# A change to a kernel

A Trainium2 kernel in Tile. Each change is traced through the code before it is run; then its result is given, and at the end why.

## The inputs

From the reference program:

~~~python
kernel_name = 'mk_adj_preln_d2_adj_256_fd6e89'
def setup_inputs(seed: int = 0):
    np.random.seed(seed)
    _w = jnp.asarray
    def _rec_inputs():
        import jax
        import jax.numpy as jnp
        _gk = jax.random.key(seed)
        x = -0.0002928 + 1 * jax.random.normal(jax.random.fold_in(_gk, 1), (16, 1024, 256), jnp.float32)
        _a = jax.random.bernoulli(jax.random.fold_in(_gk, 2), 0.0078125, (1024, 1024))
        _a = jnp.logical_or(_a, jnp.swapaxes(_a, -1, -2))
        _a = jnp.logical_or(_a, jnp.eye(1024, dtype=bool))
        _af = _a.astype(jnp.float32)
        _af = _af * jax.random.uniform(jax.random.fold_in(_gk, 3), (1024, 1024), jnp.float32, 0.05, 5.06092)
        adj = _af
        return x, adj
    x, adj = _rec_inputs()
    def _L0_gnn_setup():
        import jax, jax.numpy as jnp
        import numpy as np
        HEADS = 4
        key = jax.random.key(seed)
        k1, k2, k3 = jax.random.split(key, 3)
        B, N, C = (16, 1024, 256)
        x = jax.random.normal(k1, (B, N, C), dtype=jnp.float32)
        para = jnp.ones((1, C, 32, 32), dtype=jnp.float32)
        adj = jax.random.normal(k2, (N, N), dtype=jnp.float32)
        kv_w = jax.random.normal(k3, (C, 2 * C), dtype=jnp.float32) * 0.02
        return {'x': x, 'para': para, 'adj': adj, 'kv_w': kv_w}
    _L0_gnn_all = _L0_gnn_setup()
    _L0_gnn_in = {k: v for k, v in _L0_gnn_all.items() if k in ('para', 'kv_w', )}
    del _L0_gnn_all
    def _L1_gnn_setup():
        import jax, jax.numpy as jnp
        import numpy as np
        EPS = 1e-05
        def _batchnorm(x, gamma, beta):
            mu = jnp.mean(x, axis=0)
            var = jnp.var(x, axis=0)
            return (x - mu) * jax.lax.rsqrt(var + EPS) * gamma + beta
        key = jax.random.key(seed)
        ks = jax.random.split(key, 4)
        b, n, d, h, o = (32, 2048, 256, 512, 256)
        features = jax.random.normal(ks[0], (b, n, d), dtype=jnp.float32)
        A = jax.random.uniform(ks[1], (n, n), dtype=jnp.float32)
        lim1 = float(np.sqrt(6.0 / (d + h)))
        W1 = jax.random.uniform(ks[2], (h, d), minval=-lim1, maxval=lim1, dtype=jnp.float32)
        b1 = jnp.zeros((h,), jnp.float32)
        lim2 = float(np.sqrt(6.0 / (h + o)))
        W2 = jax.random.uniform(ks[3], (o, h), minval=-lim2, maxval=lim2, dtype=jnp.float32)
        b2 = jnp.zeros((o,), jnp.float32)
        g1 = jnp.ones((h,), jnp.float32)
        be1 = jnp.zeros((h,), jnp.float32)
        g2 = jnp.ones((o,), jnp.float32)
        be2 = jnp.zeros((o,), jnp.float32)
        return {'features': features, 'A': A, 'W1': W1, 'b1': b1, 'g1': g1, 'be1': be1, 'W2': W2, 'b2': b2, 'g2': g2, 'be2': be2}
    _L1_gnn_all = _L1_gnn_setup()
    _L1_gnn_in = {k: v for k, v in _L1_gnn_all.items() if k in ('W1', 'b1', 'g1', 'be1', 'W2', 'b2', 'g2', 'be2', )}
    del _L1_gnn_all
    return {
        "x": x,
        "adj": adj,
        "L0_gnn_para": _L0_gnn_in["para"],
        "L0_gnn_kv_w": _L0_gnn_in["kv_w"],
        "L1_gnn_W1": _L1_gnn_in["W1"],
        "L1_gnn_b1": _L1_gnn_in["b1"],
        "L1_gnn_g1": _L1_gnn_in["g1"],
        "L1_gnn_be1": _L1_gnn_in["be1"],
        "L1_gnn_W2": _L1_gnn_in["W2"],
        "L1_gnn_b2": _L1_gnn_in["b2"],
        "L1_gnn_g2": _L1_gnn_in["g2"],
        "L1_gnn_be2": _L1_gnn_in["be2"],
    }
~~~

## The kernel

This version passes the check below. Parts that the changes do not touch are left out, as marked.

~~~python
import math
from contextlib import ExitStack
import concourse.bass as bass
import concourse.tile as tile
from concourse import mybir
from concourse.bass import ts
from concourse.masks import make_identity
from concourse._compat import with_exitstack
F32 = mybir.dt.float32
AF = mybir.ActivationFunctionType
ALU = mybir.AluOpType
AX = mybir.AxisListType
PSUM = bass.MemoryType.PSUM
DRAM = bass.MemoryType.DRAM
P = 128
# ... lines 16 to 33 left out
    W2: bass.AP,
    b2: bass.AP,
    g2: bass.AP,
    be2: bass.AP,
    out: bass.AP,
    flag: bass.AP,
):
    nc = tc.nc
    B, N, C = x.shape
    HD = C // HEADS
    F1 = W1.shape[0]
    NC = N // P
    CC = C // P
# ... lines 47 to 53 stand in the diff
    ps_s = ctx.enter_context(tc.tile_pool(name="fps_s", bufs=3, space=PSUM))
# ... lines 55 to 60 stand in the diff
    make_identity(nc, ident)
    ones = const.tile([P, 32], F32, tag="ones", name="f_ones")
    nc.vector.memset(ones, 1.0)
    mhalf = const.tile([P, NC], F32, tag="mhalf", name="f_mhalf")
    nc.vector.memset(mhalf, -0.5)
    def column(src, n, name):
        t = const.tile([P, n], F32, tag=name, name=f"f_{name}")
        nc.gpsimd.dma_start(t, src.rearrange("(f p) -> p f", p=P))
        return t
    b1_t, g1_t, be1_t = column(b1, FC, "b1"), column(g1, FC, "g1"), column(be1, FC, "be1")
    b2_t, g2_t, be2_t = column(b2, CC, "b2"), column(g2, CC, "g2"), column(be2, CC, "be2")
    lasting = ctx.enter_context(tc.tile_pool(name="flasting", bufs=1))
    LASTING = ["z"] * 6 + ["w2n", "w2T"]
    st1 = const.tile([P, FC, TT, 6], F32, tag="st1", name="f_st1")
    rec = const.tile([P, B, NC, HEADS], F32, tag="rec", name="f_rec")
    def batchnorm_affine(st, n, gamma, beta, name, offset=None):
# ... lines 77 to 80 left out
        nc.vector.tensor_scalar_add(var, mv[:, :, 1], EPS)
        rstd = const.tile([P, n], F32, tag=f"{name}_rstd", name=f"f_{name}_rstd")
        nc.gpsimd.tensor_tensor(rstd, var, mhalf[:, :n], ALU.pow)
        s = const.tile([P, n], F32, tag=f"{name}_s", name=f"f_{name}_s")
        nc.vector.tensor_mul(s, rstd, gamma)
        if offset is not None:
            nc.vector.tensor_add(mv[:, :, 0], mv[:, :, 0], offset)
        ms = const.tile([P, n], F32, tag=f"{name}_ms", name=f"f_{name}_ms")
        nc.vector.tensor_mul(ms, mv[:, :, 0], s)
        t = const.tile([P, n], F32, tag=f"{name}_t", name=f"f_{name}_t")
        nc.vector.tensor_sub(t, beta, ms)
        return s, t
    with ExitStack() as stage:
# ... lines 94 to 101 stand in the diff
            nc.sync.dma_start(xt, x[b].rearrange("(c p) d -> p c d", p=P))
            return xt
        xs = {0: load_x(0)}
        adj_t = []
        for c in range(NC):
            t = lasting.tile(
                [P, N], F32, tag=LASTING[c], name=f"f_adj_{c}", bufs=6 if c < 6 else 1
            )
            nc.sync.dma_start(t, adj[ts(c, P), :])
            adj_t.append(t)
        kvw_t = big.tile([P, CC, 2 * C], F32, tag="kvw", name="f_kvw")
        nc.sync.dma_start(kvw_t, kv_w.rearrange("(c p) d -> p c d", p=P))
        xs[1] = load_x(1)
        para_v = para.rearrange("o (c p) h w -> p (o c) (h w)", p=P)
        class Norm:
# ... lines 117 to 133 left out
            def relu(self, c0, c1):
                if c0 == 0:
# ... lines 136 to 138 left out
                    self.h = two.tile([P, NC, C], F32, tag="h", name=f"f_h_{self.name}")
                for c in range(c0, c1):
                    nc.scalar.activation(
                        self.h[:, c, :],
                        self.xt[:, c, :],
                        AF.Relu,
                        bias=self.shift[:, c : c + 1],
                        scale=self.rstd[:, c : c + 1],
                        accum_out=None if self.sums is None else self.sums[:, c : c + 1],
                    )
        norms, hs, sums_of, cols, rows, ws = {}, {}, {}, {}, {}, {}
        def prepare_start(b):
            sums_of[b] = small.tile([P, NC], F32, tag="sums", name=f"f_sums_{b}")
            norms[b] = Norm(xs[b], f"a{b}", sums_of[b])
            norms[b].stats(0, NC)
            norms[b].invert()
# ... lines 155 to 171 stand in the diff
                w, rows[b], AF.Tanh, bias=cols[b][:, c : c + 1], scale=0.5 / C
            )
            bits = w.bitcast(I32)
            nc.vector.tensor_scalar(bits, bits, 0x7FFFFFFF, None, ALU.bitwise_and)
            nc.vector.scalar_tensor_tensor(w, w, 1.0, adj_t[c], ALU.subtract, ALU.mult)
            ws[b, c] = w
        def turn_h(b, d):
            ps = ps_s.tile([P, NC, P], F32, tag="s", name=f"f_hps_{b}_{d}")
            for c in range(NC):
                nc.tensor.transpose(ps[:, c, :], hs[b][:, c, ts(d, P)], ident)
            t = w4.tile([P, N], F32, tag="w4", name=f"f_hT_{b}_{d}")
            nc.vector.tensor_copy(t, ps.rearrange("p c q -> p (c q)"))
            return t
        def graph(b, between):
            gps = [ps_s.tile([P, N], F32, tag="s", name=f"f_gps_{b}_{d}") for d in range(CC)]
            hT = [None, None]
            for c in range(NC):
                for step in between.get(c, ()):
                    step()
                w = ws.pop((b, c))
                for d in range(CC):
                    for g in range(NH):
# ... lines 194 to 202 left out
            for step in between.get(NC, ()):
                step()
            para_t = []
            for d in range(CC):
                t = w4.tile([P, N], F32, tag="w4", name=f"f_para_{b}_{d}")
                nc.sync.dma_start(t, para_v[:, d, :])
                para_t.append(t)
            kT = big.tile([P, CC, N], F32, tag="kT", name=f"f_kT_{b}")
            qT = big.tile([P, CC, N], F32, tag="qT", name=f"f_qT_{b}")
            v = big.tile([P, NC, C], F32, tag="v", name=f"f_v_{b}")
            for d in range(CC):
                ps = ps_s.tile([P, N], F32, tag="s", name=f"f_kps_{b}_{d}")
                for g in range(NH):
# ... lines 216 to 223 left out
                nc.scalar.copy(kT[:, d, :], ps)
                nc.vector.tensor_mul(qT[:, d, :], gps[d], para_t[d])
                nc.scalar.activation(qT[:, d, :], qT[:, d, :], AF.Relu, scale=-SCALE)
            for c4 in range(0, NC, 4):
                ps = ps_s.tile([P, 4, C], F32, tag="s", name=f"f_vps_{b}_{c4}")
                for i in range(4):
                    for e in range(CC):
                        nc.tensor.matmul(
                            ps[:, i, :],
                            hT[e][:, ts(c4 + i, P)],
                            kvw_t[:, e, C : 2 * C],
                            start=(e == 0),
                            stop=(e == CC - 1),
                        )
                nc.scalar.copy(v[:, c4 : c4 + 4, :], ps)
# ... lines 239 to 250 stand in the diff
                        nc.tensor.matmul(
                            ps[:, e, :],
                            kT[rows_e, pair, ts(m, P)],
                            qT[rows_e, pair, ts(g, 512)],
                            start=True,
                            stop=True,
                        )
                    p = pp.tile([P, 2, 512], F32, tag="p", name=f"f_p_{b}_{s}_{m}")
                    nc.scalar.activation(p, ps, AF.Exp)
                    p_of[s, m] = p
                    if m == 1:
                        acc = pp.tile(
                            [P, 2, 512], F32, tag="acc", name=f"f_acc_{b}_{s}", bufs=2
                        )
                        nc.vector.tensor_add(acc, p_of[s, 0], p)
# ... lines 266 to 277 stand in the diff
                            o_of[s][e * HD : (e + 1) * HD, :],
                            v[:, m, ts(2 * pair + e, HD)],
                            p[:, e, :],
# ... lines 281 to 290 stand in the diff
                def denominators():
                    ps = ps_t.tile([P, 512], F32, tag="t", name=f"f_sps_{b}_{g}")
                    for pair in range(HEADS // 2):
                        acc = acc_of.pop(2 * g + pair)
                        for e in range(2):
                            hd = 2 * pair + e
                            nc.tensor.matmul(
                                ps[32 * hd : 32 * hd + 32, :],
                                ones,
                                acc[:, e, :],
                                start=True,
                                stop=True,
                            )
                    t = half.tile([P, 512], F32, tag="half", name=f"f_sums_{b}_{g}")
                    nc.scalar.copy(t, ps)
                    kept["sums"] = t
                def invert():
                    ps = ps_t.tile([P, 4, P], F32, tag="t", name=f"f_stps_{b}_{g}")
                    for j in range(4):
                        nc.tensor.transpose(ps[:, j, :], kept["sums"][:, ts(j, P)], ident)
# ... lines 311 to 314 left out
                def add(j2):
                    c = 4 * g + j2
                    ps = ps_t.tile([P, 2, C], F32, tag="t", name=f"f_ops_{b}_{c}")
                    for j in range(2):
                        for pair in range(HEADS // 2):
                            nc.tensor.transpose(
                                ps[:, j, ts(pair, P)],
                                oT_of[2 * g + pair][:, ts(j2 + j, P)],
                                ident,
                            )
                    t = half.tile([P, 2 * HEADS, HD], F32, tag="half", name=f"f_att_{b}_{c}")
                    nc.vector.tensor_mul(
                        t,
                        ps.rearrange("p j (h d) -> p (j h) d", d=HD),
                        rec[:, b, c : c + 2, :]
                        .rearrange("p j h -> p (j h)")
                        .unsqueeze(2)
                        .to_broadcast([P, 2 * HEADS, HD]),
                    )
                    here = xt[:, c : c + 2, :].rearrange("p j c -> p (j c)")
# ... lines 335 to 351 stand in the diff
            return ahatT[:, KH * k : KH * (k + 1), ts(j, 512)]
        def third_tiles(b, k):
            return [
                pp.tile([P, 2, 512], F32, tag="p", name=f"f_t{k}_{b}_{i}") for i in range(KH // 2)
            ]
        def make_thirds(b):
            made = [third_tiles(b, k) for k in range(3)]
            for i in range(KH // 2):
                at = slice(2 * i, 2 * i + 2)
                b11, b12 = block(0, 0)[:, at, :], block(0, 1)[:, at, :]
                b21, b22 = block(1, 0)[:, at, :], block(1, 1)[:, at, :]
                nc.vector.tensor_sub(made[1][i], b22, b12)
# ... lines 364 to 376 left out
        def linear1(b, h1, thirds, between):
            def a(i, k):
                return h1[:, KH * k : KH * (k + 1), ts(i, P)]
            def pair_of_sums(n):
                return pp.tile([P, 2, KH, P], F32, tag="acc", name=f"f_hs{n}_{b}", bufs=2)
# ... lines 382 to 387 left out
            def product(ps, left, right):
                for m in range(KH):
                    nc.tensor.matmul(
                        ps,
                        left[:, m, :],
                        right(m),
                        start=(m == 0),
                        stop=(m == KH - 1),
                    )
            def new(n):
                return ps_s.tile([P, 512], F32, tag="s", name=f"f_aps{n}_{b}")
            def resident(k, j):
                return lambda m: block(k, j)[:, m, :]
            def third(k):
                return lambda m: thirds[k][m // 2][:, m % 2, :]
            def kept(n):
                return half.tile([P, 512], F32, tag="half", name=f"f_u{n}_{b}")
            agg = [
                w4.tile([P, CC, 512], F32, tag="w4", name=f"f_aggT_{b}_{g}") for g in range(NH)
            ]
            m1 = new(1)
            product(m1, a(0, 0), resident(0, 0))
            u1 = kept(1)
            nc.scalar.copy(u1, m1)
            m2 = new(2)
            product(m2, a(0, 1), resident(1, 0))
            nc.vector.tensor_add(agg[0][:, 0, :], u1, m2)
            m6 = new(6)
# ... lines 416 to 426 stand in the diff
            nc.vector.tensor_add(u2, u2, m5)
            m4 = new(4)
            product(m4, a(1, 1), third(2))
            nc.vector.tensor_sub(agg[0][:, 1, :], u3, m4)
# ... lines 431 to 437 stand in the diff
                ps = ps_s.tile([P, 2, 512], F32, tag="s", name=f"f_zps_{t}_{f2}")
                z = w4.tile([P, 2, 512], F32, tag="w4", name=f"f_z1_{t}_{f2}")
                for i in range(2):
                    f = f2 + i
                    for d in range(CC):
                        nc.tensor.matmul(
                            ps[:, i, :],
                            w1T[:, d, ts(f, P)],
                            aggT[:, d, :],
                            start=(d == 0),
                            stop=(d == CC - 1),
# ... lines 449 to 470 stand in the diff
            if b < B:
                xs[b] = load_x(b)
        ahatT = big.tile([P, NC, N], F32, tag="ahatT", name="f_ahatT")
        deg = small.tile([P, NC], F32, tag="deg", name="f_deg", bufs=1)
        rsum = small.tile([P, NC], F32, tag="rsum", name="f_rsum", bufs=1)
        diag = small.tile([P, NC], F32, tag="diag", name="f_diag", bufs=1)
        dinv = small.tile([P, NC], F32, tag="dinv", name="f_dinv", bufs=1)
        drow = []
        def turn_adj(i, copy):
            ps = ps_s.tile([P, NC, P], F32, tag="s", name=f"f_adjps_{i}")
            for m in range(NC):
                nc.tensor.transpose(ps[:, m, :], adj_t[i][:, ts(m, P)], ident)
            copy(ahatT[:, :, ts(i, P)], ps)
        def unused(name):
            return pp.tile([P, N], F32, tag="p", name=f"f_unused_{name}")
# ... lines 486 to 504 left out
        def roots_row():
            t = pp.tile([P, N], F32, tag="p", name="f_drow")
            ps = ps_s.tile([P, NC, P], F32, tag="s", name="f_drowps")
            for c in range(NC):
                nc.tensor.transpose(ps[:, c, :], dinv[:, c : c + 1].to_broadcast([P, P]), ident)
            nc.scalar.copy(t, ps.rearrange("p c q -> p (c q)"))
            drow.append(t)
# ... lines 512 to 521 left out
        with tc.manual_schedule(engines={ENG.PE, ENG.Activation, ENG.DVE, ENG.Pool}):
            prepare_start(0)
            for i in range(2):
                turn_adj(i, nc.scalar.copy)
            prepare_end(0)
            for i in range(2, 4):
                turn_adj(i, nc.vector.tensor_copy)
            prepare_row(0)
            weights(0, 0)
            for i in range(4, 6):
                turn_adj(i, nc.vector.tensor_copy)
            weights(0, 1)
            w1n = w4.tile([P, FC, C], F32, tag="w4", name="f_w1n")
            nc.sync.dma_start(w1n, W1.rearrange("(f p) d -> p f d", p=P))
            w1T = big.tile([P, CC, F1], F32, tag="w1T", name="f_w1T")
            def turn_w1():
                nc.scalar.copy(w1T.rearrange("p d f -> p (d f)"), turned(w1n, FC, CC, "w1"))
            qkv = graph(
                0,
                {
                    0: [lambda: weights(0, 2)],
                    1: [lambda: weights(0, 3), lambda: turn_adj(6, nc.scalar.copy)],
                    2: [turn_w1, lambda: weights(0, 4), lambda: prepare_start(1)],
                    3: [lambda: weights(0, 5), lambda: turn_adj(7, nc.scalar.copy)],
                    4: [lambda: weights(0, 6), lambda: prepare_end(1)],
                    5: [lambda: weights(0, 7)],
                    7: [lambda: prepare_row(1)],
                },
            )
            diagonal()
# ... lines 552 to 559 stand in the diff
                left = attention(b, *qkv, hooks)
                def more(c):
                    return lambda: weights(b + 1, c)
                norm = Norm(xs[b], f"b{b}")
                between = {
                    0: [more(4), left[0], lambda: norm.stats(0, 4)],
                    1: [more(5), left[1]],
                    2: [left[2], more(6)],
                    3: [left[3], more(7), lambda: norm.stats(4, NC), norm.invert],
                    6: [lambda: norm.relu(0, 4)],
                    7: [lambda: norm.relu(4, NC)],
                    8: [lambda: leave(b), lambda: arrive(b + 2)],
                }
                if b == 0:
                    for m in range(NC):
                        between.setdefault(m // 2, []).append(lambda m=m: row_sums(m))
                        between[m // 2].append(lambda m=m: column_sums(m))
                    between[4] = [roots]
                    between[5] = [roots_row]
                    for m in range(NC):
                        between[5 + m // 4].append(lambda m=m: scale_adj(m))
                if b + 1 < B:
                    if 0 < b < B - 2:
                        thirds = load_thirds(b)
                    qkv = graph(b + 1, between)
                    if b == 0:
                        thirds = make_thirds(b)
                if b + 2 < B:
                    linear1_all(
# ... lines 589 to 595 stand in the diff
                    kept_h = norm.h
                else:
                    w2T = lasting.tile([P, FC, C], F32, tag="w2T", name="f_w2T")
                    def first():
                        norm.stats(0, 4)
# ... lines 601 to 606 stand in the diff
                        nc.scalar.copy(
                            w2T.rearrange("p f c -> p (f c)"), turned(w2n, CC, FC, "w2")
                        )
                        norm.relu(0, NC)
# ... lines 611 to 618 stand in the diff
        xts = {}
        def load_x1(b):
            xts[b] = io.tile([P, NC, C], F32, tag="x1", name=f"f_x1t_{b}")
            nc.sync.dma_start(xts[b], x1_d[b].rearrange("(p i) d -> p i d", i=NC))
        st2 = big.tile([P, CC, TT, 6], F32, tag="st2", name="f_st2")
        with tc.manual_schedule(engines={ENG.PE, ENG.Activation, ENG.DVE, ENG.Pool, ENG.SP}):
            s1, t1 = batchnorm_affine(st1, FC, g1_t, be1_t, "bn1")
            z2 = big.tile([P, CC, B, NC, P], F32, tag="z2", name="f_z2")
            every = rec.rearrange("p b c h -> p (b c h)")
            bad = const.tile([P, 4], F32, tag="bad", name="f_bad")
            nc.vector.tensor_reduce(bad[:, 0:1], every, AX.X, ALU.max)
            nc.vector.tensor_reduce(bad[:, 1:2], every, AX.X, ALU.min)
# ... lines 631 to 636 left out
            for t in range(TT):
                zs = []
                for f2 in range(0, FC, 2):
                    z = lasting.tile([P, 2, 512], F32, tag="z", name=f"f_z_{t}_{f2}", bufs=6)
                    nc.sync.dma_start(z, z1_d[t][:, f2 : f2 + 2, :])
                    zs.append(z)
                for f in range(FC):
                    nc.scalar.activation(
# ... lines 645 to 647 left out
                        bias=t1[:, f : f + 1],
# ... lines 649 to 653 left out
                for c in range(CC):
                    for f in range(FC):
                        nc.tensor.matmul(
# ... lines 657 to 660 left out
                            stop=(f == FC - 1),
                        )
                for c in range(CC):
                    b, g = divmod(t, NH)
                    mine = z2[:, c, b, :, ts(g, P // NH)]
# ... lines 666 to 672 left out
            for b in range(B):
                xt = xts.pop(b)
                for c in range(CC):
                    mine = z2[:, c, b, :, :].rearrange("p i q -> p (i q)")
                    nc.scalar.activation(
                        mine,
                        mine,
                        AF.Identity,
                        bias=t2[:, c : c + 1],
# ... lines 682 to 694 left out
                if b + AHEAD < B:
# ... lines 696 to 713 left out
):
    args = (x, adj, para, kv_w, W1, b1, g1, be1, W2, b2, g2, be2, out)
    pool = ctx.enter_context(tc.tile_pool(name="flag", bufs=1))
# ... lines 717 to 737 left out
):
    nc = tc.nc
    B, N, C = x.shape
    HD = C // HEADS
    F1 = W1.shape[0]
    NC = N // P
    CC = C // P
    FC = F1 // P
    NH = N // 512
    TT = B * N // 512
    SCALE = (1.0 + 1e-06) / (math.sqrt(HD) + 1e-06)
    const = ctx.enter_context(tc.tile_pool(name="const", bufs=1))
    dram = ctx.enter_context(tc.tile_pool(name="dram", bufs=1, space=DRAM))
    ps_s = ctx.enter_context(tc.tile_pool(name="ps_s", bufs=2, space=PSUM))
    ps_t = ctx.enter_context(tc.tile_pool(name="ps_t", bufs=2, space=PSUM))
    ps_o = ctx.enter_context(tc.tile_pool(name="ps_o", bufs=2, space=PSUM))
    x1_d = [dram.tile([P, NC, C], F32, tag=f"x1_{b}", name=f"x1_{b}") for b in range(B)]
    z1_d = [dram.tile([P, FC, 512], F32, tag=f"z1_{t}", name=f"z1_{t}") for t in range(TT)]
# ... lines 756 to 765 left out
    b1_t, g1_t, be1_t = column(b1, FC, "b1"), column(g1, FC, "g1"), column(be1, FC, "be1")
    b2_t, g2_t, be2_t = column(b2, CC, "b2"), column(g2, CC, "g2"), column(be2, CC, "be2")
    st1 = const.tile([P, FC, TT, 6], F32, tag="st1", name="st1")
# ... lines 769 to 783 left out
    with ExitStack() as stage:
        big = stage.enter_context(tc.tile_pool(name="big", bufs=1))
        two = stage.enter_context(tc.tile_pool(name="two", bufs=2))
        w4 = stage.enter_context(tc.tile_pool(name="w4", bufs=3))
        pp = stage.enter_context(tc.tile_pool(name="pp", bufs=8))
        ptp = stage.enter_context(tc.tile_pool(name="ptp", bufs=3))
        small = stage.enter_context(tc.tile_pool(name="small", bufs=3))
        def load_x(b):
            xt = two.tile([P, NC, C], F32, tag="x", name=f"x_{b}")
# ... lines 793 to 795 left out
        adj_t = big.tile([P, NC, N], F32, tag="adj", name="adj_t")
# ... lines 797 to 800 left out
        para_t = big.tile([P, CC, N], F32, tag="para", name="para_t")
        nc.sync.dma_start(para_t, para.rearrange("o (c p) h w -> p (o c) (h w)", p=P))
        w1n = w4.tile([P, FC, C], F32, tag="w4", name="w1n")
        nc.sync.dma_start(w1n, W1.rearrange("(f p) d -> p f d", p=P))
        w1T = big.tile([P, CC, F1], F32, tag="w1T", name="w1T")
        for d in range(CC):
            ps = ps_t.tile([P, FC, P], F32, tag="t", name=f"w1ps_{d}")
            for f in range(FC):
                nc.tensor.transpose(ps[:, f, :], w1n[:, f, ts(d, P)], ident)
            nc.vector.tensor_copy(w1T[:, d, :], ps.rearrange("p f q -> p (f q)"))
        def layernorm_relu(xt, name, sums=None):
# ... lines 812 to 823 left out
            h = two.tile([P, NC, C], F32, tag="h", name=f"h_{name}")
            for c in range(NC):
                nc.scalar.activation(
# ... lines 827 to 829 left out
                    bias=shift[:, c : c + 1],
                    scale=rstd[:, c : c + 1],
                    accum_out=None if sums is None else sums[:, c : c + 1],
                )
            return h
        def prepare(b, xt):
# ... lines 836 to 839 left out
            hT = big.tile([P, CC, N], F32, tag="hT", name=f"hT_{b}")
            for d in range(CC):
                for g in range(NH):
# ... lines 843 to 846 left out
            row = big.tile([P, N], F32, tag="row", name=f"row_{b}")
            for g in range(NH):
# ... lines 849 to 853 left out
                nc.scalar.copy(row[:, ts(g, 512)], ps)
            return h, hT, row, col
        def graph(b, h, hT, row, col):
            gps = [ps_s.tile([P, N], F32, tag="s", name=f"gps_{b}_{d}") for d in range(CC)]
            for c in range(NC):
                w = w4.tile([P, N], F32, tag="w4", name=f"w_{b}_{c}")
                nc.scalar.activation(w, row, AF.Tanh, bias=col[:, c : c + 1], scale=0.5 / C)
# ... lines 861 to 864 left out
                for d in range(CC):
                    for g in range(NH):
# ... lines 867 to 873 left out
            kT = big.tile([P, CC, N], F32, tag="kT", name=f"kT_{b}")
            for d in range(CC):
                for g in range(NH):
# ... lines 877 to 885 left out
                    nc.scalar.copy(kT[:, d, ts(g, 512)], ps)
            qT = big.tile([P, CC, N], F32, tag="qT", name=f"qT_{b}")
# ... lines 888 to 891 left out
            for c in range(0, NC, 2):
# ... lines 893 to 902 left out
                nc.scalar.copy(v[:, c : c + 2, :], ps)
            return qT, kT, v
        def scores(b, pair, quarter, j, qT, kT, group):
            c = 2 * quarter + j
            for e in range(2):
                rows = slice(e * HD, (e + 1) * HD)
                s = ps_s.tile([P, N], F32, tag="s", name=f"s_{b}_{pair}_{c}_{e}")
                for g in range(NH):
                    nc.tensor.matmul(
                        s[:, ts(g, 512)],
                        qT[rows, pair, ts(c, P)],
                        kT[rows, pair, ts(g, 512)],
                        start=True,
                        stop=True,
                    )
                i = 2 * j + e
                nc.vector.tensor_reduce(
                    group["nmax"][:, i : i + 1], s, AX.X, ALU.max, negate=True
                )
                p = pp.tile([P, N], F32, tag="p", name=f"p_{b}_{pair}_{c}_{e}")
                nc.scalar.activation(
                    p,
                    s,
                    AF.Exp,
                    bias=group["nmax"][:, i : i + 1],
                    accum_out=group["sums"][:, i : i + 1],
                )
                group["p"][i] = p
        def turn(group, m):
# ... lines 932 to 938 left out
            if m % 2:
                nc.scalar.copy(to, of)
# ... lines 941 to 943 left out
        def values(group, v, ms):
            b, pair, quarter = group["id"]
            if group["o"] is None:
                group["o"] = ps_o.tile([P, 2 * P], F32, tag="o", name=f"o_{b}_{pair}_{quarter}")
                group["pt"] = turn(group, 0)
            for m in ms:
                pt = group["pt"]
                if m + 1 < NC:
                    group["pt"] = turn(group, m + 1)
                for e in range(2):
                    nc.tensor.matmul(
                        group["o"][e * HD : (e + 1) * HD, :],
                        v[:, m, ts(2 * pair + e, HD)],
                        pt[:, e, :],
                        start=(m == 0),
                        stop=(m == NC - 1),
                    )
        def add_to_x(group, xt):
            b, pair, quarter = group["id"]
            oT = ptp.tile([P, 2 * P], F32, tag="oT", name=f"oT_{b}_{pair}_{quarter}", bufs=2)
            nc.scalar.copy(oT, group["o"])
            rec = small.tile([P, 4], F32, tag="rec", name=f"rec_{b}_{pair}_{quarter}")
            nc.vector.reciprocal(rec, group["sums"])
            ps = ps_o.tile([P, 2, P], F32, tag="o", name=f"ops_{b}_{pair}_{quarter}")
            for j in range(2):
                nc.tensor.transpose(ps[:, j, :], oT[:, ts(j, P)], ident)
# ... lines 970 to 980 left out
        def linear1(b, h1):
            for g in range(NH):
                aggT = w4.tile([P, CC, 512], F32, tag="w4", name=f"aggT_{b}_{g}")
                for d in range(CC):
                    ps = ps_t.tile([P, 512], F32, tag="t", name=f"aps_{b}_{g}_{d}")
                    for m in range(NC):
                        nc.tensor.matmul(
                            ps,
                            h1[:, m, ts(d, P)],
                            ahatT[:, m, ts(g, 512)],
                            start=(m == 0),
                            stop=(m == NC - 1),
                        )
                    nc.vector.tensor_copy(aggT[:, d, :], ps)
                t = NH * b + g
                for f2 in range(0, FC, 2):
                    z = w4.tile([P, 2, 512], F32, tag="w4", name=f"z1_{t}_{f2}")
                    for i in range(2):
                        f = f2 + i
                        ps = ps_t.tile([P, 512], F32, tag="t", name=f"zps_{t}_{f}")
                        for d in range(CC):
                            nc.tensor.matmul(
                                ps,
                                w1T[:, d, ts(f, P)],
                                aggT[:, d, :],
                                start=(d == 0),
                                stop=(d == CC - 1),
                            )
                        nc.scalar.activation(z[:, i, :], ps, AF.Identity, bias=b1_t[:, f : f + 1])
                        nc.vector.bn_stats(st1[:, f, t, :], z[:, i, :])
                    nc.gpsimd.dma_start(z1_d[t][:, f2 : f2 + 2, :], z)
        ready = prepare(0, x_next)
        ahatT = big.tile([P, NC, N], F32, tag="ahatT", name="ahatT")
# ... lines 1014 to 1016 left out
        for m in range(NC):
            for g in range(NH):
# ... lines 1019 to 1026 left out
            on = small.tile([P, P], F32, tag="on", name=f"on_{m}", bufs=1)
# ... lines 1028 to 1033 left out
        drow = w4.tile([P, N], F32, tag="w4", name="drow")
        for g in range(NH):
# ... lines 1036 to 1038 left out
                on = small.tile([P, P], F32, tag="on", name=f"on2_{c}", bufs=1)
# ... lines 1040 to 1046 left out
        h1 = None
        for b in range(B):
            xt = x_next
            if b + 1 < B:
                x_next = load_x(b + 1)
            qT, kT, v = graph(b, *ready)
            if h1 is not None:
                linear1(b - 1, h1)
            before = None
            todo = [(pair, quarter) for pair in range(HEADS // 2) for quarter in range(NC // 2)]
            for n, (pair, quarter) in enumerate(todo):
# ... lines 1058 to 1065 left out
                for j in range(2):
                    scores(b, pair, quarter, j, qT, kT, group)
                    if before is not None:
                        values(before, v, range(j * NC // 2, (j + 1) * NC // 2))
                if before is not None:
                    add_to_x(before, xt)
                before = group
                if n == len(todo) // 2 and b + 1 < B:
                    ready = prepare(b + 1, x_next)
            values(before, v, range(NC))
            add_to_x(before, xt)
            nc.gpsimd.dma_start(x1_d[b], xt)
            h1 = layernorm_relu(xt, f"b{b}")
        linear1(B - 1, h1)
    with ExitStack() as stage:
        big = stage.enter_context(tc.tile_pool(name="big2", bufs=1))
        io = stage.enter_context(tc.tile_pool(name="io", bufs=3))
        w2n = big.tile([P, CC, F1], F32, tag="w2n", name="w2n")
        nc.sync.dma_start(w2n, W2.rearrange("(c p) f -> p c f", p=P))
        w2T = big.tile([P, FC, C], F32, tag="w2T", name="w2T")
        for f2 in range(0, FC, 2):
            ps = ps_t.tile([P, 2, CC, P], F32, tag="t", name=f"w2ps_{f2}")
            for i in range(2):
                for c in range(CC):
                    nc.tensor.transpose(ps[:, i, c, :], w2n[:, c, ts(f2 + i, P)], ident)
            nc.vector.tensor_copy(
                w2T[:, f2 : f2 + 2, :].rearrange("p f c -> p (f c)"),
# ... lines 1093 to 1095 left out
        s1, t1 = batchnorm_affine(st1, FC, g1_t, be1_t, "bn1")
        z2 = big.tile([P, CC, TT, 512], F32, tag="z2", name="z2")
        for t in range(TT):
            z = io.tile([P, FC, 512], F32, tag="z", name=f"z_{t}")
            nc.sync.dma_start(z, z1_d[t])
            for f in range(FC):
                nc.scalar.activation(
                    z[:, f, :], z[:, f, :], AF.Relu, bias=t1[:, f : f + 1], scale=s1[:, f : f + 1]
                )
            for c in range(CC):
                ps = ps_t.tile([P, 512], F32, tag="t", name=f"z2ps_{t}_{c}")
                for f in range(FC):
                    nc.tensor.matmul(
                        ps, w2T[:, f, ts(c, P)], z[:, f, :], start=(f == 0), stop=(f == FC - 1)
# ... lines 1110 to 1113 left out
        for t in range(TT):
            b, g = divmod(t, NH)
            xt = io.tile([P, 4, C], F32, tag="x1", name=f"x1t_{t}")
            nc.sync.dma_start(xt, x1_d[b][:, 4 * g : 4 * g + 4, :])
            for c in range(CC):
                nc.scalar.activation(
                    z2[:, c, t, :],
                    z2[:, c, t, :],
                    AF.Identity,
                    bias=t2[:, c : c + 1],
# ... lines 1124 to 1138 left out
def kernel(**inputs):
# ... lines 1140 to 1146 left out
    for name in _INS:
        a = _np.ascontiguousarray(inputs[name])
        arrays[f"in_{name}_dram"] = a
        args.append(nc.dram_tensor(f"in_{name}_dram", a.shape, _mybir.dt.from_np(a.dtype), kind="ExternalInput").ap())
    for i, (shape, dtype) in enumerate(_OUTS):
        dt = _mybir.dt.from_np(_np.dtype(dtype))
        args.append(nc.dram_tensor(f"out_{i}_dram", shape, dt, kind="ExternalOutput").ap())
# ... lines 1154 to 1158 left out
~~~

## The check

Each version is built for the chip and then run in the instruction-level simulator with its race detector on. The run must end, and the outputs must be finite and agree with the reference within bounds. A version can fail by a data race, a semaphore race, a deadlock, NaN or inf, wrong values, a read of memory that it has not written, or a refusal by the build. The simulator fills memory that was never written with NaN and refuses most reads of bytes that still belong to an earlier tile. Tile gives a tile its slot at its first write; tiles of one tag take their slots in the order in which the code first writes them, while other ready work may be reordered; a deadlock over slots is found when the kernel is built.

## Change 1, to the kernel above

~~~diff
--- before.py
+++ after.py
@@ -47,7 +47,6 @@
     FC = F1 // P
     NH = N // 512
     TT = B * N // 512
-    G = 4
     SCALE = (1.0 + 1e-06) / (math.sqrt(HD) + 1e-06)
     const = ctx.enter_context(tc.tile_pool(name="fconst", bufs=1))
     dram = ctx.enter_context(tc.tile_pool(name="fdram", bufs=1, space=DRAM))
@@ -55,6 +54,7 @@
     ps_o = ctx.enter_context(tc.tile_pool(name="fps_o", bufs=1, space=PSUM))
     ps_t = ctx.enter_context(tc.tile_pool(name="fps_t", bufs=1, space=PSUM))
     x1_d = [dram.tile([N, C], F32, tag=f"fx1_{b}", name=f"fx1_{b}") for b in range(B)]
+    row_d = [dram.tile([N], F32, tag=f"frow_{b}", name=f"frow_{b}") for b in range(B)]
     t_d = [dram.tile([P, 4, 512], F32, tag=f"ft_{k}", name=f"ft_{k}") for k in range(3)]
     z1_d = [dram.tile([P, FC, 512], F32, tag=f"fz1_{t}", name=f"fz1_{t}") for t in range(TT)]
     ident = const.tile([P, P], F32, tag="ident", name="f_ident")
@@ -94,8 +94,8 @@
         big = stage.enter_context(tc.tile_pool(name="fbig", bufs=1))
         two = stage.enter_context(tc.tile_pool(name="ftwo", bufs=2))
         w4 = stage.enter_context(tc.tile_pool(name="fw4", bufs=5))
-        pp = stage.enter_context(tc.tile_pool(name="fpp", bufs=7))
-        half = stage.enter_context(tc.tile_pool(name="fhalf", bufs=5))
+        pp = stage.enter_context(tc.tile_pool(name="fpp", bufs=NC))
+        half = stage.enter_context(tc.tile_pool(name="fhalf", bufs=4))
         small = stage.enter_context(tc.tile_pool(name="fsmall", bufs=2))
         def load_x(b):
             xt = two.tile([P, NC, C], F32, tag="x", name=f"f_x_{b}")
@@ -155,17 +155,21 @@
         def prepare_end(b):
             norms[b].relu(0, NC)
             hs[b] = norms.pop(b).h
+        def prepare_row(b):
             cols[b] = small.tile([P, NC], F32, tag="col", name=f"f_col_{b}")
             nc.vector.tensor_scalar_mul(cols[b], sums_of[b], -0.5 / C)
-        def prepare_row(b):
             row = big.tile([P, N], F32, tag="row", name=f"f_row_{b}")
+            rows[b] = row
+            if b > 1:
+                nc.sync.dma_start(row_d[b].rearrange("(c p) -> p c", p=P), sums_of[b])
+                nc.sync.dma_start(row, row_d[b].unsqueeze(0).to_broadcast([P, N]))
+                return
             ps = ps_s.tile([P, NC, P], F32, tag="s", name=f"f_rps_{b}")
             for c in range(NC):
                 nc.tensor.transpose(
                     ps[:, c, :], sums_of[b][:, c : c + 1].to_broadcast([P, P]), ident
                 )
             nc.scalar.copy(row, ps.rearrange("p c q -> p (c q)"))
-            rows[b] = row
         def weights(b, c):
             w = w4.tile([P, N], F32, tag="w4", name=f"f_w_{b}_{c}")
             nc.scalar.activation(
@@ -239,12 +243,10 @@
             return qT, kT, v
         def attention(b, qT, kT, v, hooks):
             steps = [(g, pair) for g in range(NH) for pair in range(HEADS // 2)]
-            groups = [(s, m0) for s in range(len(steps)) for m0 in range(0, NC, G)]
             p_of, acc_of, oT_of, o_of = {}, {}, {}, {}
-            def scores(i):
-                s, m0 = groups[i]
+            def scores(s):
                 g, pair = steps[s]
-                for m in range(m0, m0 + G):
+                for m in range(NC):
                     ps = ps_s.tile([P, 2, 512], F32, tag="s", name=f"f_s_{b}_{s}_{m}")
                     for e in range(2):
                         rows_e = slice(e * HD, (e + 1) * HD)
@@ -266,12 +268,10 @@
                         acc_of[s] = acc
                     elif m > 1:
                         nc.vector.tensor_add(acc_of[s], acc_of[s], p)
-            def values(i):
-                s, m0 = groups[i]
+            def values(s):
                 g, pair = steps[s]
-                if m0 == 0:
-                    o_of[s] = ps_o.tile([P, 512], F32, tag="o", name=f"f_o_{b}_{s}")
-                for m in range(m0, m0 + G):
+                o_of[s] = ps_o.tile([P, 512], F32, tag="o", name=f"f_o_{b}_{s}")
+                for m in range(NC):
                     p = p_of.pop((s, m))
                     for e in range(2):
                         nc.tensor.matmul(
@@ -281,10 +281,9 @@
                             start=(m == 0),
                             stop=(m == NC - 1),
                         )
-                if m0 + G == NC:
-                    oT = half.tile([P, 512], F32, tag="half", name=f"f_oT_{b}_{s}")
-                    nc.scalar.copy(oT, o_of.pop(s))
-                    oT_of[s] = oT
+                oT = half.tile([P, 512], F32, tag="half", name=f"f_oT_{b}_{s}")
+                nc.scalar.copy(oT, o_of.pop(s))
+                oT_of[s] = oT
             def finish(g):
                 xt = xs[b]
                 kept = {}
@@ -335,17 +334,15 @@
                     nc.vector.tensor_add(here, here, t.rearrange("p h d -> p (h d)"))
                 return [denominators, invert, lambda: add(0), lambda: add(2)]
             first = finish(0)
-            for i in range(len(groups)):
+            for i in range(len(steps)):
                 scores(i)
                 for step in hooks.get(i, ()):
                     step()
-                if i >= 5:
-                    first[i - 4]()
-                if i > 0:
-                    values(i - 1)
-                if i == 4:
-                    first[0]()
-            values(len(groups) - 1)
+                if i >= 2:
+                    first[2 * i - 3]()
+                values(i)
+                if i in (1, 2):
+                    first[2 * i - 2]()
             return finish(1)
         KH = NC // 2
         def block(k, j):
@@ -416,11 +413,12 @@
             product(m6, s2, third(0))
             u2 = kept(2)
             nc.vector.tensor_add(u2, u1, m6)
-            between[0](agg[0])
+            between[0]()
             m7 = new(7)
             product(m7, s3, third(1))
             u3 = kept(3)
             nc.vector.tensor_add(u3, u2, m7)
+            between[1]()
             m5 = new(5)
             product(m5, s1, resident(0, 1))
             nc.vector.tensor_add(agg[1][:, 1, :], u3, m5)
@@ -431,7 +429,7 @@
             m3 = new(3)
             product(m3, s4, resident(1, 1))
             nc.vector.tensor_add(agg[1][:, 0, :], u2, m3)
-            between[1](agg[1])
+            between[2](agg)
         def linear1_out(b, g, aggT):
             t = NH * b + g
             for f2 in range(0, FC, 2):
@@ -449,22 +447,21 @@
                         )
                 for i in range(2):
                     f = f2 + i
-                    nc.scalar.activation(
-                        z[:, i, :], ps[:, i, :], AF.Identity, bias=b1_t[:, f : f + 1]
-                    )
+                    if g + 1 == NH and f2 + 2 == FC:
+                        nc.vector.tensor_scalar_add(z[:, i, :], ps[:, i, :], b1_t[:, f : f + 1])
+                    else:
+                        nc.scalar.activation(
+                            z[:, i, :], ps[:, i, :], AF.Identity, bias=b1_t[:, f : f + 1]
+                        )
                 for i in range(2):
                     nc.vector.bn_stats(st1[:, f2 + i, t, :], z[:, i, :])
                 nc.sync.dma_start(z1_d[t][:, f2 : f2 + 2, :], z)
-        def linear1_all(b, h1, thirds, after_first=lambda: None, after_second=lambda: None):
-            kept = {}
-            def first(aggT):
-                kept["agg"] = aggT
-                after_first()
-            def second(aggT):
-                linear1_out(b, 0, kept["agg"])
-                after_second()
-                linear1_out(b, 1, aggT)
-            linear1(b, h1, thirds, [first, second])
+        def linear1_all(b, h1, thirds, early, late, last):
+            def second(agg):
+                linear1_out(b, 0, agg[0])
+                last()
+                linear1_out(b, 1, agg[1])
+            linear1(b, h1, thirds, [early, late, second])
         def leave(b):
             nc.sync.dma_start(x1_d[b].rearrange("(c p) d -> p c d", p=P), xs[b])
         def arrive(b):
@@ -552,8 +549,8 @@
             for b in range(B):
                 hooks = {}
                 if b + 1 < B:
-                    at = (0, 1, 2, 4) if b else (2, 3, 4, 6)
-                    hooks = {at[c]: [lambda c=c: weights(b + 1, c)] for c in range(4)}
+                    for c in range(4):
+                        hooks.setdefault(c // 2, []).append(lambda c=c: weights(b + 1, c))
                 else:
                     w2n = lasting.tile([P, CC, F1], F32, tag="w2n", name="f_w2n")
                     nc.sync.dma_start(w2n, W2.rearrange("(c p) f -> p c f", p=P))
@@ -589,7 +586,8 @@
                         b,
                         norm.h,
                         thirds,
-                        lambda: (prepare_start(b + 2), prepare_end(b + 2)),
+                        lambda: prepare_start(b + 2),
+                        lambda: prepare_end(b + 2),
                         lambda: prepare_row(b + 2),
                     )
                 elif b + 1 < B:
@@ -601,6 +599,7 @@
                         left[1]()
                     def second():
                         left[2]()
+                    def third():
                         left[3]()
                         norm.stats(4, NC)
                         norm.invert()
@@ -611,8 +610,10 @@
                         leave(b)
                     left[0]()
                     thirds = load_thirds(b)
-                    linear1_all(b - 1, kept_h, thirds, first, second)
-                    linear1_all(b, norm.h, thirds)
+                    def nothing():
+                        pass
+                    linear1_all(b - 1, kept_h, thirds, first, second, third)
+                    linear1_all(b, norm.h, thirds, nothing, nothing, nothing)
     with ExitStack() as stage:
         big = stage.enter_context(tc.tile_pool(name="fbig2", bufs=1))
         io = stage.enter_context(tc.tile_pool(name="fio", bufs=AHEAD))
~~~

### Trace

1. The diff, hunk by hunk.
 - `G = 4` is removed.
 - `row_d`: 16 new DRAM tiles of [1024] F32.
 - `fpp` bufs 7 -> 8; `fhalf` bufs 5 -> 4.
 - `prepare_row` takes over `cols`; for b > 1 it makes `row` through DRAM instead of PE and `ps_s`.
 - `scores`/`values` handle a whole step of 8 chunks; tags `s`, `p`, `acc`, `o`, `half`.
 - The attention loop runs 4 steps, with `values(i)` in the same trip and `first[...]` re-indexed.
 - `linear1` calls `between[0]()`, a new `between[1]()` after u3, and `between[2](agg)`.
 - `linear1_out`: two bias adds per batch move to VectorE.
 - `linear1_all`: three callbacks `early, late, last`.
 - Weights hooks fall at i = 0 and 1.
 - The call for b + 2 is split over three callbacks.
 - The last batch has `first`, `second`, `third`, and `nothing` for its second call.

2. `G`: its users `groups` and `m0` are removed in the same diff, and no printed line of this function still names it. Closed.

3. Row through DRAM. The first write stores `sums_of[b]` under `"(c p) -> p c"`, so DRAM element 128c + p holds sums[p, c]. The read broadcasts [1, 1024] over 128 partitions. The PE path gave `row[:, 128c + q]` = sums[q, c], so the values agree. Is the load ordered after the store? The Trainium skill's DMA page says that two DMAs on one queue are not ordered and that a wait on the first one's completion is needed. `row_d[b]` is a tile of a Tile pool, so this read-after-write is a tracked dependency and gets that wait. `rows[b] = row` stands before the early return. Tag `row` has one slot; row b+2 is written in the `linear1` of trip b, after `graph(b + 1)` has run the last `weights(b + 1, 7)`. Closed.

4. `cols` moved later: `weights(b, 0)` needs it. For b = 0, `prepare_row(0)` stands before `weights(0, 0)`. For b = 1 it runs in `graph(0)` at step 7, before the hooks of trip 0. For later batches it runs in `last`, before the next attention. Present in time.

5. Tag `p`, 8 slots. Trip i = 0: `scores(0)` writes 8 tiles and `values(0)` reads all 8. Trip 1: the first `p` waits for matmuls of `values(0)`, which are earlier on PE. The same holds through i = 3. The thirds need 3 x 2 = 6 of 8. No cycle here.

6. Loop indices: i = 1 calls `first[0]`; i = 2 calls `first[1]`, then `first[2]`; i = 3 calls `first[3]`. Each runs once and in order. `denominators` pops acc 0 and 1, both made by the end of trip 1. Tag `acc` has 2 slots: acc_2 at i = 2 takes one after `first[0]` at i = 1. Tag `o` has one slot, and `oT` copies each out before the next. Fine.

7. Tag `half`, 4 slots, inside attention. After trip 1: oT_0, oT_1, sums = 3. Trip 2: `invert` reads sums for the last time, oT_2 makes at most 4, then att takes the slot of sums. Trip 3: `first[3]` writes the second att after the first one's add, then oT_3 follows the last reads of oT_0 and oT_1. Fits.

8. Tag `half` in middle batches. `left[0..3]` run in `graph(b + 1)`, with oT_2, oT_3, and sums or att = 3. Then `linear1` has u1, u2, u3 with callbacks that only prepare x. At most 3. Fits.

9. Tag `half` in the last batch, b = 15. Here `left` is spread over `linear1_all(b - 1, ...)`. `left[0]()` leaves oT_2, oT_3, sums. `u1 = kept(1)` is the fourth. Then `nc.vector.tensor_add(u2, u1, m6)` needs a fifth. Does this stop for ever? Sums is last read by the PE transposes of `invert`, called in `between[0]()`. On PE they follow the m6 product and need only `ps_t`, freed by the ScalarE copy in `denominators`. PE reaches them without u2, sums is released, and VectorE goes on. This place closes, though only because the two engines run apart.

10. Next in the same call: `nc.vector.tensor_add(u3, u2, m7)`. u1 is dead after u2. Live: oT_2, oT_3, u2, u3 = 4 of 4. Now the new `between[1]()` runs `late`, which is `second`: `left[2]()`, that is `add(0)`. It allocates `t = half.tile(... f_att ...)` and writes it with `nc.vector.tensor_mul`. Which of the four can be released first?
 - u2: still read by `nc.vector.tensor_add(u2, u2, m5)` and by `nc.vector.tensor_add(agg[1][:, 0, :], u2, m3)`, both after `between[1]()`.
 - u3: still read by `nc.vector.tensor_add(agg[1][:, 1, :], u3, m5)` and `nc.vector.tensor_sub(agg[0][:, 1, :], u3, m4)`, also later.
 - oT_2 and oT_3: each is read again by `left[3]()`, `add(2)`, at `ts(j2 + j, P)` = blocks 2 and 3. It runs in `third`, and its transposes write a `ps_t` tile of tag `t`, one slot, held by the `ps` of `add(0)` until that same `tensor_mul` has read it.

11. Can another engine break it, as in step 9? The readers that would free u2 and u3 are VectorE instructions, and the block opens with `tc.manual_schedule(engines={ENG.PE, ENG.Activation, ENG.DVE, ENG.Pool})`, which names DVE, so they keep the written order behind the `tensor_mul`. The Trainium skill's PSUM page also has VectorE's queue as strict FIFO. The oT slots wait on `ps_t`, which waits on the `tensor_mul`. All four slots lead back to the instruction that waits. With the former 5 slots, and with `left[2]` not called until after `linear1_out(b, 0, ...)`, this point did not arise.

12. Remaining places. `nc.vector.tensor_scalar_add(z[:, i, :], ps[:, i, :], b1_t[...])` has one PSUM tensor input, a [P, 1] scalar and an SBUF output, which is legal. The weights hooks leave 4 `w4` tiles live of 5 after attention, as the former hooks did. `fpp` grows by 4 KiB and `fhalf` shrinks by 2 KiB per partition; the total cannot be formed from the printed lines.

13. Weighing. The row through DRAM closes on the tracked tile dependency. The fault of steps 10 and 11 does not depend on timing: it stands in the order of VectorE's instructions in the last batch and on a count of 5 tiles for 4 slots. The only doubt is whether the manual schedule could let VectorE's later adds pass the `tensor_mul`; its DVE entry speaks against that. The forecast is a deadlock over slots of tag `half`, found at the build.

Verdict before the run: it deadlocks (chance of passing: 7 in 100).

### Result

The version deadlocked.

~~~text
DeadlockException: Deadlock detected!
Tile f_z_3_0_10775 (needed by I-10776, InstDMACopy from kernel.py::642) is waiting for a slot of tag 'z' of pool 'flasting' (bufs=6); all of that tag's slots are held by f_z_0_0_10712, f_z_0_2_10714, f_z_1_0_10733, f_z_1_2_10735, f_z_2_0_10754, f_z_2_2_10756.
Tile f_att_15_4_10468 (needed by I-10469, InstTensorTensor from kernel.py::325) is waiting for a slot of tag 'half' of pool 'fhalf' (bufs=4); all of that tag's slots are held by f_oT_15_2_10304, f_oT_15_3_10387, f_u2_14_10440, f_u3_14_10461.
Tile f_zps_28_0_10490 (needed by I-10492, InstMatmult from kernel.py::441) is waiting for a slot of tag 's' of pool 'fps_s' (bufs=3); all of that tag's slots are held by f_aps3_14_10484, f_aps4_14_10478, f_aps5_14_10471.
If the tiles on a line above must be live at the same time, raise bufs= for their tag or give some of them another tag.
  line 1155, in kernel: with _tile.TileContext(nc) as tc:
~~~

## Trying a fix

Step 10 found this fault: `left[2]()` in `between[1]` makes `f_att_15_4` the fifth `half` tile, against `bufs=4` held by `f_oT_15_2`, `f_oT_15_3`, `f_u2_14` and `f_u3_14`. The three `aps` tiles named on the `f_zps_28_0` line wait behind it.

~~~diff
--- before.py
+++ after.py
@@ -598,7 +598,6 @@
                         norm.stats(0, 4)
                         left[1]()
-                    def second():
+                    def third():
                         left[2]()
-                    def third():
                         left[3]()
                         norm.stats(4, NC)
@@ -613,5 +612,5 @@
                     def nothing():
                         pass
-                    linear1_all(b - 1, kept_h, thirds, first, second, third)
+                    linear1_all(b - 1, kept_h, thirds, first, nothing, third)
                     linear1_all(b, norm.h, thirds, nothing, nothing, nothing)
     with ExitStack() as stage:
~~~

`third` runs after the last reads of u2 and u3, so the first att finds a slot beside oT_2 and oT_3, and both att tiles make at most 4. The order becomes that of the passing kernel, and no pool grows. The message shows u3 placed, so the tight spot at u2 resolves. What remains is a fault hidden behind this one: the DRAM row. Passing is likely. Chance of passing: 87 in 100.

The patched version passed the check.

The pass confirms that calling `left[2]()` in `third` removes the slot cycle, and that pool space and the DRAM row satisfy the check, though the patched version was not run on a chip. The patch cures the fault for the check. It gives up, in the last batch only, running `add(0)` between m7 and m5; the middle batches keep their split.

## Why change 1 failed

A tile waits until a slot of its tag is released, and it waits for ever when each holder's last reader stands behind the waiting write; the message shows the first half, and the manual schedule that names DVE fixes the second. Before the change, `half` had five slots, and `left[2]()` ran after the last reads of u2 and u3. Either one was enough at this point.

On a chip. The build stops while the instructions are being ordered, so no program exists and nothing reaches a chip.

The trace in hindsight. Steps 10 and 11 decided it and hold: the first counts the slots, and the second shows why no other engine frees one. Step 9's count of a fifth tile at u2 is right, and its closing is borne out, since the message shows u2 and u3 both holding slots. Step 11 rested on the `manual_schedule` engine list for VectorE's order; the result agrees with it. The pass of the patched version settles the DRAM row, the VectorE bias add and the space question left open in step 12, for the simulator and the build only. The message's line on tag `z` is no second fault: its tiles belong to the second stage, whose reads stand behind the stopped first stage, and it went with a patch that leaves that tag alone.

To carry over. When a tag loses a slot, or a callback that writes a tile of that tag moves earlier in a fixed engine order, list the live tiles at the new call point and find for each the last reader. If the live tiles fill every slot and all those readers stand behind the new writer, the build deadlocks.
